# A change to a kernel

A Trainium2 kernel in Tile. Each change is traced through the code before it is run; then its result is given, and at the end why.

## The inputs

From the reference program:

~~~python
kernel_name = 'mk_recurrent_d1_jaxref_r8_0770d9'
_drawn_inputs = setup_inputs
def setup_inputs(seed: int=0):
    np.random.seed(seed)
    _w = jnp.asarray
    def _L0_attn_setup():
        import jax, jax.numpy as jnp
        import numpy as np
        K_FACTOR = 0.5
        key = jax.random.key(seed)
        k1, k2, k3, k4 = jax.random.split(key, 4)
        B, S, H, I = (1, 256, 512, 1376)
        x = jax.random.normal(k1, (B, S, H), dtype=jnp.float32)
        w_gate = jax.random.normal(k2, (I, H), dtype=jnp.float32) * 0.02
        w_up = jax.random.normal(k3, (I, H), dtype=jnp.float32) * 0.02
        w_down = jax.random.normal(k4, (H, I), dtype=jnp.float32) * 0.02
        return {'x': x, 'w_gate': w_gate, 'w_up': w_up, 'w_down': w_down}
    _L0_attn_in = _L0_attn_setup()
    def _L0_ffn_setup():
        import jax, jax.numpy as jnp
        import numpy as np
        DIM = 512
        INTER = 128
        E = 16
        GROUPS = 4
        LIM = 2
        K = 2
        SHARED_INTER = 2 * INTER
        SCALE = 1.0
        key = jax.random.key(seed)
        ks = jax.random.split(key, 16)
        def n(k, shape, s=0.02):
            return jax.random.normal(k, shape, jnp.float32) * s
        return {'x': jax.random.normal(ks[0], (1, 256, DIM), jnp.float32), 'router_w': n(ks[1], (DIM, E)), 'router_b': n(ks[2], (E,)), 'router_bias': n(ks[3], (E,), 1.0), 'ew1': n(ks[4], (E, DIM, INTER)), 'eb1': n(ks[5], (E, INTER)), 'ew2': n(ks[6], (E, DIM, INTER)), 'eb2': n(ks[7], (E, INTER)), 'ew3': n(ks[8], (E, INTER, DIM)), 'eb3': n(ks[9], (E, DIM)), 'sw1': n(ks[10], (DIM, SHARED_INTER)), 'sb1': n(ks[11], (SHARED_INTER,)), 'sw2': n(ks[12], (DIM, SHARED_INTER)), 'sb2': n(ks[13], (SHARED_INTER,)), 'sw3': n(ks[14], (SHARED_INTER, DIM)), 'sb3': n(ks[15], (DIM,))}
    _L0_ffn_in = _L0_ffn_setup()
    _d = {'L0_attn_x': _L0_attn_in['x'], 'L0_attn_w_gate': _L0_attn_in['w_gate'], 'L0_attn_w_up': _L0_attn_in['w_up'], 'L0_attn_w_down': _L0_attn_in['w_down'], 'L0_ffn_router_w': _L0_ffn_in['router_w'], 'L0_ffn_router_b': _L0_ffn_in['router_b'], 'L0_ffn_router_bias': _L0_ffn_in['router_bias'], 'L0_ffn_ew1': _L0_ffn_in['ew1'], 'L0_ffn_eb1': _L0_ffn_in['eb1'], 'L0_ffn_ew2': _L0_ffn_in['ew2'], 'L0_ffn_eb2': _L0_ffn_in['eb2'], 'L0_ffn_ew3': _L0_ffn_in['ew3'], 'L0_ffn_eb3': _L0_ffn_in['eb3'], 'L0_ffn_sw1': _L0_ffn_in['sw1'], 'L0_ffn_sb1': _L0_ffn_in['sb1'], 'L0_ffn_sw2': _L0_ffn_in['sw2'], 'L0_ffn_sb2': _L0_ffn_in['sb2'], 'L0_ffn_sw3': _L0_ffn_in['sw3'], 'L0_ffn_sb3': _L0_ffn_in['sb3']}
    _x0 = _d['L0_attn_x']
    _d['L0_attn_x'] = jax.random.normal(jax.random.fold_in(jax.random.key(seed), 1), (4, 256, 512), dtype=_x0.dtype)
    del _x0
    return _d
def setup_inputs(seed=0):
    import zlib
    import numpy as np
    out = dict(_drawn_inputs(seed))
    spreads = {}
    factors = {}
    for name, (base, spread) in spreads.items():
        noise = np.random.default_rng([zlib.crc32(name.encode()), seed]).standard_normal(out[name].shape)
        drawn = base * np.exp(spread * noise) if base else spread * noise
        out[name] = jnp.asarray(drawn.astype(out[name].dtype))
    for name, factor in factors.items():
        out[name] = (out[name] * factor).astype(out[name].dtype)
    return out
~~~

## The kernel

This version passes the check below. Parts that the changes do not touch are left out, as marked.

~~~python
from contextlib import ExitStack
import concourse.bass as bass
import concourse.tile as tile
from concourse import mybir
from concourse.bass import ts
from concourse.masks import make_identity
from concourse._compat import with_exitstack
F32 = mybir.dt.float32
F16 = mybir.dt.float16
BF16 = mybir.dt.bfloat16
I32 = mybir.dt.int32
AF = mybir.ActivationFunctionType
# ... lines 13 to 16 left out
P = 128
H = 512
HC = H // P
I = 1376
IC = (I + P - 1) // P
K_DROP = I // 2
N_TOK = 1024
HALF = 512
TPH = HALF // P
E = 16
NG = 4
EPG = E // NG
NCH = E + 2
EPS = 1e-5
NEG = -3.0e38
COLS = [(0, 512), (512, 512), (1024, I - 1024)]
AIM = K_DROP + 3.5
C0 = 0.78
DENS = 0.6135
NEAR = 3.6**2
GAINS = (1.0, 1.0, 0.5, 0.5, 0.5)
ROW_BUFS = 4
X_BUFS = 4
WA = 4 * N_TOK + 14 * P
SLOTS = 2
# ... lines 42 to 48 stand in the diff
    ctx: ExitStack,
    tc: tile.TileContext,
    x: bass.AP,
    wg: bass.AP,
    wu: bass.AP,
    wd: bass.AP,
    wexp: bass.AP,
    bcols: bass.AP,
    b3: bass.AP,
    rw: bass.AP,
    rb: bass.AP,
    rbias: bass.AP,
    out: bass.AP,
):
    nc = tc.nc
    const = ctx.enter_context(tc.tile_pool(name="const", bufs=1))
    big = ctx.enter_context(tc.tile_pool(name="big", bufs=1))
    rows = ctx.enter_context(tc.tile_pool(name="rows", bufs=1))
    work = ctx.enter_context(tc.tile_pool(name="work", bufs=2))
    small = ctx.enter_context(tc.tile_pool(name="small", bufs=2))
    route = ctx.enter_context(tc.tile_pool(name="route", bufs=1))
    dram = ctx.enter_context(tc.tile_pool(name="dram", bufs=2, space=DRAM))
    ps = ctx.enter_context(tc.tile_pool(name="ps", bufs=4, space=PSUM))
    ps_y = ctx.enter_context(tc.tile_pool(name="ps_y", bufs=4, space=PSUM))
    def psum(name):
        return ps.tile([P, 512], F32, tag="mm", name=name)
    NT = N_TOK // P
    x_sb = big.tile([P, NT, H], F32, tag="x", name="x_sb")
    for t in range(NT):
        nc.sync.dma_start(x_sb[:, t, :], x[ts(t, P), :])
    wg_sb = big.tile([P, HC, I], F32, tag="wg", name="wg_sb")
    for c in range(HC):
        nc.sync.dma_start(wg_sb[:, c, :], wg[ts(c, P), :])
    rw_sb = const.tile([P, HC, E], F32, tag="rw", name="rw_sb")
    nc.gpsimd.dma_start(rw_sb, rw)
    rb_sb = const.tile([P, E], F32, tag="rb", name="rb_sb")
    nc.gpsimd.dma_start(rb_sb, rb.partition_broadcast(P))
# ... lines 86 to 89 left out
    b3_sb = const.tile([E + 1, H], F32, tag="b3", name="b3_sb")
    nc.gpsimd.dma_start(b3_sb, b3)
    wu_sb = big.tile([P, HC, I], F32, tag="wu", name="wu_sb")
    wd_sb = big.tile([P, IC, H], F32, tag="wd", name="wd_sb")
    def load_down_weights():
        for c in range(HC):
            nc.gpsimd.dma_start(wu_sb[:, c, :], wu[ts(c, P), :])
# ... lines 97 to 111 left out
    xnT = big.tile([P, HC, N_TOK], F32, tag="xnT", name="xnT")
    mv = const.tile([P, NT, 2], F32, tag="mv", name="mv")
    rstd = const.tile([P, NT], F32, tag="rstd", name="rstd")
    def layernorm(half):
# ... lines 116 to 120 left out
        r = rstd[:, t0 : t0 + TPH]
# ... lines 122 to 125 left out
        nc.scalar.activation(sd, var, AF.Sqrt, bias=eps_sb)
# ... lines 127 to 131 left out
        nc.vector.tensor_scalar(q, q, -0.5, 1.5, ALU.mult, ALU.add)
# ... lines 133 to 165 left out
    def router(half):
# ... lines 167 to 178 left out
        lg = route.tile([P, TPH, E], F32, tag="lg", name=f"lg{half}")
# ... lines 180 to 218 left out
    def gate_proj(t):
        s = rows.tile([P, I], F32, tag="s", name=f"s{t}", bufs=5)
        a = rows.tile([P, I], F32, tag="a", name=f"a{t}", bufs=4)
        for lo, n in COLS:
            pz = psum(f"pz{t}_{lo}")
# ... lines 224 to 236 left out
    class Search:
        def __init__(self, tiles, on_act, name):
            self.tiles, self.on_act, self.name = tiles, on_act, name
            self.cand = small.tile([P, len(tiles)], I32, tag=f"cand{on_act}", name=f"cand{name}")
            nc.vector.memset(self.cand.bitcast(F32), 2.0)
            self.bit = 30
        def count(self, i, cnt, c):
            junk = work.tile([P, I], BF16, tag="junk_d", name=f"jd{self.name}_{i}", bufs=1)
            nc.vector.tensor_scalar(
                junk, self.tiles[i], c, None, ALU.is_lt, ALU.add, accum_out=cnt
            )
        def step(self):
# ... lines 249 to 253 left out
            cnt = small.tile([P, n], F32, tag=f"cnt{self.on_act}", name=f"cnt{self.name}_{b}")
            cf = self.cand.bitcast(F32)
            for i in range(n):
                if self.on_act:
                    junk = work.tile([P, I], BF16, tag="junk_a", name=f"ja{self.name}_{b}_{i}", bufs=1)
                    nc.scalar.activation(
# ... lines 260 to 262 left out
                        bias=cf[:, i : i + 1],
                        scale=-1.0,
                        accum_out=cnt[:, i : i + 1],
# ... lines 266 to 277 left out
        def finish(self):
# ... lines 279 to 281 left out
            if self.on_act:
                one = small.tile([P, n], I32, tag="one", name=f"one{self.name}")
# ... lines 284 to 286 left out
                cnt = small.tile([P, n], F32, tag="cntx", name=f"cntx{self.name}")
# ... lines 288 to 293 left out
    def drop_smallest(t, s, a, thr):
        junk = work.tile([P, I], BF16, tag="junk_d", name=f"jl{t}", bufs=1)
        below = small.tile([P, 1], F32, tag="below", name=f"below{t}")
        nc.vector.tensor_scalar(junk, a, thr, None, ALU.is_lt, ALU.add, accum_out=below)
# ... lines 298 to 399 left out
    S, A = {}, {}
# ... lines 401 to 443 left out
):
    nc = tc.nc
    NT = N_TOK // P
    NP = NT // 2
    const = ctx.enter_context(tc.tile_pool(name="const", bufs=1))
    big = ctx.enter_context(tc.tile_pool(name="big", bufs=1))
    rows = ctx.enter_context(tc.tile_pool(name="rows", bufs=1))
    work = ctx.enter_context(tc.tile_pool(name="work", bufs=2))
    small = ctx.enter_context(tc.tile_pool(name="small", bufs=2))
    route = ctx.enter_context(tc.tile_pool(name="route", bufs=1))
# ... lines 454 to 457 left out
    def load_x(t, again=""):
        xt = work.tile([P, H], F32, tag="x", name=f"x{again}{t}", bufs=X_BUFS)
        nc.sync.dma_start(xt, x[ts(t, P), :])
        return xt
    wg_sb = big.tile([P, HC * GW], F32, tag="wA", name="wg_sb").rearrange("p (c n) -> p c n", c=HC)
    wg_v = wg.rearrange("(c p) n -> p c n", p=P)
    GQ = GW // 4
    UQ = I // 4
    def load_wg(q):
        hi = min((q + 1) * GQ, I)
        nc.sync.dma_start(wg_sb[:, :, q * GQ : hi], wg_v[:, :, q * GQ : hi])
    X = {0: load_x(0)}
    load_wg(0)
    X[NP] = load_x(NP)
# ... lines 472 to 475 left out
    for t in (1, NP + 1):
        X[t] = load_x(t)
    zeros = work.tile([P, HALF], F32, tag="m", name="zeros")
# ... lines 479 to 484 left out
    nc.scalar.activation(zeros[:, :1], zeros[:, :1], AF.Silu)
    ident = const.tile([P, P], F32, tag="ident", name="ident")
    make_identity(nc, ident)
    rb_sb = const.tile([P, E], F32, tag="rb", name="rb_sb")
    nc.gpsimd.dma_start(rb_sb, rb.partition_broadcast(P))
# ... lines 490 to 495 left out
    def iota(n, step, base, mult, name):
        v = const.tile([P, n], F32, tag=name, name=name)
        nc.gpsimd.iota(
            v, [[step, n]], base=base, channel_multiplier=mult, allow_small_or_imprecise_dtypes=True
# ... lines 500 to 505 left out
    xs = big.tile([P, 7, 2, HALF], F32, tag="xs", name="xs")
    mv = const.tile([P, NP, 2, 2], F32, tag="mv", name="mv")
    rstd = const.tile([P, NP, 2], F32, tag="rstd", name="rstd")
    def stats(j, k):
        st = small.tile([P, 6], F32, tag="st", name=f"st{j}_{k}")
        nc.vector.bn_stats(st, X[j + NP * k])
        nc.vector.bn_aggr(mv[:, j, k, :], st)
    def scale(j, k, n):
        r = rstd[:, j, k : k + n]
        ve = small.tile([P, n], F32, tag="ve", name=f"ve{j}_{k}")
        nc.vector.tensor_single_scalar(ve, mv[:, j, k : k + n, 1], EPS, ALU.add)
        ri = r.bitcast(I32)
        nc.vector.tensor_single_scalar(ri, ve.bitcast(I32), 1, ALU.logical_shift_right)
        nc.vector.tensor_scalar(ri, ri, -1.0, float(0x5F3759DF), ALU.mult, ALU.add)
        q = small.tile([P, n], F32, tag="q", name=f"q{j}_{k}")
        for _ in range(3):
            nc.vector.tensor_mul(q, r, r)
            nc.vector.tensor_mul(q, q, ve)
            nc.vector.tensor_scalar(q, q, -0.5, 1.5, ALU.mult, ALU.add)
            nc.vector.tensor_mul(r, r, q)
    def centred(j, k, scaled=True):
        xn = work.tile([P, H], F32, tag="xn", name=f"xn{j + NP * k}")
        mean = mv[:, j, k, 0:1]
        if scaled:
            nc.vector.tensor_scalar(
                xn, X[j + NP * k], mean, rstd[:, j, k : k + 1], ALU.subtract, ALU.mult
            )
        else:
            nc.vector.tensor_scalar(xn, X[j + NP * k], mean, None, ALU.subtract)
        return xn
    def turn(j, k, xn):
        pt = psum(f"pt{j + NP * k}")
        for c in range(HC):
            nc.tensor.transpose(pt[:, ts(c, P)], xn[:, ts(c, P)], ident)
        nc.scalar.copy(
            xs[:, 2 * k : 2 * k + 2, :, ts(j, P)],
            pt.rearrange("p (b c n) -> p b c n", b=2, c=2),
        )
    def sums(j):
        def blk(b):
            return xs[:, b, :, ts(j, P)]
        nc.vector.tensor_add(blk(S1), blk(A21), blk(A22))
# ... lines 548 to 558 stand in the diff
            return psum(f"p{which}{self.name}")[:, : self.n]
        def copy(self, which):
            v = work.tile([P, HALF], F32, tag=which, name=f"{which}{self.name}")[:, : self.n]
            nc.scalar.copy(v, self.al)
            return v
        def m1(self):
            self.al = self.acc("al")
            self.mm(self.al, A11, "b11", True)
            self.m = self.copy("m")
        def m6(self):
            self.mm(self.al, S2, "t2", False)
            self.u = self.copy("u")
        def m7(self):
            self.be = self.acc("be")
            self.mm(self.be, S3, "b12", True)
        def m5(self):
            self.mm(self.al, S1, "t1", False)
            self.v = self.copy("v")
        def c22(self):
            self.out22()
        def m2(self):
            self.de = self.acc("de")
            self.mm(self.de, A12, "b21", True)
            self.out11()
        def m3(self):
            self.mm(self.al, S4, "b22", False)
            self.out12()
# ... lines 586 to 591 stand in the diff
        for i, (a, b) in enumerate(terms):
            nc.tensor.matmul(
                acc, a, b, start=first and i == 0, stop=i == len(terms) - 1,
                skip_group_check=not first,
            )
    def tsum(tag, n, name):
        return big.tile([P, GW], F32, tag=tag, name=name)[:, : 2 * n].rearrange(
            "p (c n) -> p c n", c=2
        )
    def blocks(w, n, names):
        d = {"b11": w[:, 0:2, :n], "b21": w[:, 2:4, :n], "b12": w[:, 0:2, n:], "b22": w[:, 2:4, n:]}
        for k in ("t1", "t2", "t4"):
            d[k] = tsum(k, n, f"{k}{names}")
        return d
    KEYS = ("b11", "b21", "b12", "b22", "t1", "t2", "t4")
    def sum_quarter(d, lo, n, eng):
        weight_sums(eng, *(d[k][:, :, lo : lo + n] for k in KEYS))
    lg = route.tile([P, NT, E], F32, tag="lg", name="lg")
    asum = const.tile([P, NT], F32, tag="asum", name="asum")
    S, A = {}, {}
    for j in range(NP):
        for k in range(2):
            S[j + NP * k] = rows.tile([P, GW], F32, tag=f"s{j}_{k}", name=f"s{j}_{k}")
    class Columns(Unit):
        def __init__(self, name, d, j, q, n, half):
            self.name, self.d, self.j, self.q, self.n = f"{name}{j}_{q}", d, j, q, n
            self.top, self.bot = S[j], S[j + NP]
            self.l, self.r = slice(q * n, (q + 1) * n), slice(half + q * n, half + (q + 1) * n)
        def mm(self, acc, blk, key, first):
            lo = self.q * self.n
            mul_acc(
                acc,
                [
                    (xs[:, blk, c, ts(self.j, P)], self.d[key][:, c, lo : lo + self.n])
# ... lines 626 to 629 left out
    class Gate(Columns):
        def out22(self):
            nc.vector.tensor_tensor(self.bot[:, self.r], self.be, self.v, ALU.add)
        def out11(self):
            nc.vector.tensor_tensor(self.top[:, self.l], self.de, self.m, ALU.add)
        def out12(self):
            hi = min(self.r.stop, I)
            n = hi - self.r.start
            nc.scalar.activation(self.top[:, self.r.start : hi], self.al[:, :n], AF.Silu)
            if hi == I:
                nc.vector.tensor_tensor(lg[:, self.j, :], self.al[:, n:], rb_sb, ALU.add)
        def out21(self):
            nc.vector.tensor_tensor(self.bot[:, self.l], self.be, self.u, ALU.add)
            if self.q:
                nc.vector.tensor_tensor(lg[:, self.j + NP, :], self.bot[:, I:], rb_sb, ALU.add)
        def done(self):
            if self.q:
                half = GW // 2
                nc.scalar.activation(self.top[:, :half], self.top[:, :half], AF.Silu)
                nc.scalar.activation(self.bot[:, :I], self.bot[:, :I], AF.Silu)
    def gate_plain(t, q):
        n, j, k = GQ, t % NP, t // NP
        pz = psum(f"pz{t}_{q}")[:, :n]
        mul_acc(
            pz,
            [
                (xs[:, 2 * k + c // 2, c % 2, ts(j, P)], wg_sb[:, c, q * n : (q + 1) * n])
                for c in range(HC)
            ],
            True,
        )
        hi = min((q + 1) * n, I)
# ... lines 662 to 674 stand in the diff
            t = j + NP * k
            A[t] = rows.tile([P, I], F32, tag="row", name=f"a{t}", bufs=ROW_BUFS)
            nc.scalar.activation(
                A[t], S[t][:, :I], AF.Abs, accum_out=asum[:, 2 * j + k : 2 * j + k + 1]
            )
            yield
    def search(j):
        n, t0 = 2, 2 * j
        a = [A[j], A[j + NP]]
        def col(name, m=n):
# ... lines 685 to 729 stand in the diff
        def b8(ap):
            return ap.unsqueeze(2).to_broadcast([P, n, 8])
        hit = small.tile([P, n, 8], F32, tag="hit", name=f"hit{j}")
        nc.vector.tensor_tensor(
            hit, iota8.unsqueeze(1).to_broadcast([P, n, 8]), b8(cnt), ALU.is_equal
        )
        nc.vector.tensor_mul(hit, hit, v)
        thr = col("thr")
        nc.vector.tensor_reduce(thr, hit, AX.X, ALU.add)
        nc.vector.tensor_tensor(hit, v, b8(thr), ALU.is_gt)
        over = col("over")
        nc.vector.tensor_reduce(over, hit, AX.X, ALU.add)
        nc.vector.scalar_tensor_tensor(over, over, float(K_DROP), cnt, ALU.add, ALU.is_equal)
        nc.vector.scalar_tensor_tensor(over, thr, 0.0, over, ALU.is_gt, ALU.mult)
        nc.vector.tensor_scalar(bad[:, t0 : t0 + n], over, -1.0, 1.0, ALU.mult, ALU.add)
        yield
        for i in range(n):
            s = S[j + NP * i][:, :I]
            nc.vector.scalar_tensor_tensor(
                s, a[i], thr[:, i : i + 1], s, ALU.is_gt, ALU.mult
            )
            yield
    def bc(ap, n):
        return ap.unsqueeze(2).to_broadcast([P, NT, n])
    def top2(v, n, tag):
        w = order[:, E - n :].unsqueeze(1).to_broadcast([P, NT, n])
        marks = []
        for step in range(2):
            m = route.tile([P, NT], F32, tag="tm", name=f"tm{tag}{step}")
            nc.vector.tensor_reduce(m, v, AX.X, ALU.max)
            yield
            pr = route.tile([P, NT, n], F32, tag=f"pr{n}", name=f"pr{tag}{step}")
            nc.vector.tensor_tensor(pr, v, bc(m, n), ALU.is_equal)
            nc.vector.tensor_tensor(pr, pr, w, ALU.mult)
            f = route.tile([P, NT], F32, tag="tf", name=f"tf{tag}{step}")
            nc.vector.tensor_reduce(f, pr, AX.X, ALU.max)
            oh = route.tile([P, NT, n], F32, tag=f"oh{n}_{step}", name=f"oh{tag}{step}")
            nc.vector.tensor_tensor(oh, pr, bc(f, n), ALU.is_equal)
            marks.append(oh)
            yield
            if step == 0:
                v2 = route.tile([P, NT, n], F32, tag="lg" if n == E else f"v2{n}", name=f"v2{tag}")
                nc.vector.scalar_tensor_tensor(v2, oh, NEG, v, ALU.mult, ALU.add)
                v = v2
        both = route.tile([P, NT, n], F32, tag=f"both{n}", name=f"both{tag}")
        nc.vector.tensor_add(both, marks[0], marks[1])
        return both
    def scores():
        mx = route.tile([P, NT], F32, tag="mx", name="mx")
        nc.vector.tensor_reduce(mx, lg, AX.X, ALU.max)
        nc.vector.tensor_tensor(lg, lg, bc(mx, E), ALU.subtract)
        sc = route.tile([P, NT, E], F32, tag="sc", name="sc")
        nc.scalar.activation(sc, lg, AF.Exp)
        yield
        yield
        sm = route.tile([P, NT], F32, tag="sm", name="sm")
        nc.vector.tensor_reduce(sm, sc, AX.X, ALU.add)
        nc.vector.reciprocal(sm, sm)
        nc.vector.tensor_tensor(sc, sc, bc(sm, E), ALU.mult)
        nc.vector.tensor_tensor(
            sc, sc, rbias_sb.unsqueeze(1).to_broadcast([P, NT, E]), ALU.add
        )
        return sc
    slots, mix, routed_w = [], [], []
# ... lines 794 to 799 left out
    def routing():
        sc = yield from scores()
        yield
        gm = route.tile([P, NT, NG], F32, tag="gm", name="gm")
        nc.vector.tensor_reduce(
            gm, sc.rearrange("p t (g e) -> p t g e", g=NG), AX.X, ALU.max
        )
        keep = yield from top2(gm, NG, "g")
        nc.vector.tensor_scalar(keep, keep, -1.0, -NEG, ALU.add, ALU.mult)
        mk = route.tile([P, NT, E], F32, tag="mk", name="mk")
        nc.vector.tensor_tensor(
            mk.rearrange("p t (g e) -> p (t g) e", g=NG),
            sc.rearrange("p t (g e) -> p (t g) e", g=NG),
            keep.rearrange("p t g -> p (t g)").unsqueeze(2).to_broadcast([P, NT * NG, EPG]),
            ALU.add,
        )
        yield
        both = yield from top2(mk, E, "e")
        for _ in range(3):
            yield
        pc = psum("pc")
        nc.tensor.matmul(
            pc[:, : NT * E], ones, both.rearrange("p t e -> p (t e)"), start=True, stop=True
        )
        yield
        yield
        use = route.tile([P, E], F32, tag="use", name="use")
        nc.vector.tensor_reduce(
            use, pc[:, : NT * E].rearrange("p (t e) -> p e t", t=NT), AX.X, ALU.add
        )
        nc.vector.scalar_tensor_tensor(use, use, 0.0, order, ALU.is_gt, ALU.mult)
        first = route.tile([P, 8], F32, tag="first", name="first")
        nc.vector.max(first, use)
        nc.vector.tensor_single_scalar(
            bad[:, NT : NT + 1], first[:, SLOTS : SLOTS + 1], 0.0, ALU.is_gt
        )
        back = route.tile([P, SLOTS], F32, tag="back", name="back")
        nc.vector.tensor_single_scalar(back, first[:, :SLOTS], -3.0 * P, ALU.mult)
# ... lines 838 to 841 left out
        nc.vector.tensor_scalar(
            grow, first[:, :SLOTS], -1.0, expid[:, 0:1], ALU.mult, ALU.add
        )
        for j in range(SLOTS):
            w = w12(f"r{j}")
            for k in range(2):
                fetch(w[:, ts(k, H)], w_rows, wrow[:, j, k : k + 1])
            routed_w.append(w)
        for j in range(SLOTS):
            b3r = work.tile([P, H], F32, tag="xn", name=f"b3r{j}")
            fetch(b3r, b3, grow[:, j : j + 1])
            b = route.tile([P, 2], F32, tag=f"bs{j}", name=f"bs{j}")
            gs = route.tile([P, NT], F32, tag=f"gs{j}", name=f"gs{j}")
            slots.append((wrow[:, j, 2:3], b))
            mix.append((gs, b3r))
        yield
        gates = both
        nc.vector.tensor_mul(gates, both, sc)
        for j in range(SLOTS):
            mark = route.tile([P, E], F32, tag="mark", name=f"mark{j}")
            nc.vector.tensor_scalar(mark, use, first[:, j : j + 1], None, ALU.is_equal)
            for k in range(2):
                tmp = route.tile([P, E], F32, tag="btmp", name=f"btmp{j}{k}")
                nc.vector.scalar_tensor_tensor(
                    tmp, bcols_sb[:, k * NCH : k * NCH + E], 1.0, mark, ALU.mult, ALU.mult,
                    accum_out=slots[j][1][:, k : k + 1],
                )
            pick = route.tile([P, NT, E], F32, tag="mk", name=f"pick{j}")
            nc.vector.tensor_tensor(
                pick, gates, mark.unsqueeze(1).to_broadcast([P, NT, E]), ALU.mult
            )
            nc.vector.tensor_reduce(mix[j][0], pick, AX.X, ALU.add)
            yield
    class Up(Columns):
        def times(self, s, acc, part):
            nc.vector.tensor_tensor(part, acc, part, ALU.add)
            nc.gpsimd.tensor_tensor(s, s, part, ALU.mult)
        def out22(self):
            self.times(self.bot[:, self.r], self.be, self.v)
        def out11(self):
            self.times(self.top[:, self.l], self.de, self.m)
        def out12(self):
            s = self.top[:, self.r]
            nc.vector.tensor_mul(s, s, self.al)
        def out21(self):
            self.times(self.bot[:, self.l], self.be, self.u)
    class Expert(Unit):
        n = HALF
        def __init__(self, name, w, b1, b2, i):
            self.name, self.b1, self.b2, self.i = name, b1, b2, i
            at = {"b12": 0, "b22": 1, "b11": 2, "b21": 3, "t1": 4, "t2": 5, "t4": 6}
            self.d = {
                k: w[:, 2 * P * i : 2 * P * (i + 1)].rearrange("p (c n) -> p c n", c=2)
                for k, i in at.items()
            }
        def prepare(self):
            weight_sums(nc.vector, *(self.d[k] for k in KEYS))
        def mm(self, acc, blk, key, first):
            mul_acc(acc, [(self.d[key][:, c, :], xs[:, blk, c, :]) for c in range(2)], first)
# ... lines 901 to 911 stand in the diff
            nc.vector.tensor_mul(self.hb, self.hb, self.u)
    def experts_out(t, g, ex):
        def down_expert(name, which):
# ... lines 915 to 924 stand in the diff
        for j, (gs, b3r) in enumerate(mix):
            py = down_expert(f"r{j}", ex[2 + j : 3 + j])
            nc.vector.scalar_tensor_tensor(g, py, gs[:, t : t + 1], g, ALU.mult, ALU.add)
            yield
        nc.scalar.activation(g, g, AF.Silu)
    def turn_product(t, sT):
        s = S[t]
        for c0 in range(0, IC, 4):
            n = min(4, IC - c0)
            pt = psum(f"ps{t}_{c0}")
            for c in range(c0, c0 + n):
                w = min(P, I - c * P)
                nc.tensor.transpose(pt[:w, ts(c - c0, P)], s[:, c * P : c * P + w], ident)
# ... lines 938 to 942 left out
            if full < n:
                w = I - (c0 + full) * P
                nc.scalar.copy(sT[:w, c0 + full, :], pt[:w, ts(full, P)])
    def finish(t, g, sT, xt, pieces=1):
        for k in range(pieces):
            cols = ts(k, H // pieces)
            po = psum(f"po{t}_{k}")[:, : H // pieces]
            terms = []
            for c in range(IC):
                w = min(P, I - c * P)
                terms.append((sT[:w, c, :], wd_sb[:w, c, cols]))
            mul_acc(po, terms, True)
            nc.vector.tensor_mul(g[:, cols], po, g[:, cols])
            add = nc.gpsimd if pieces == 1 else nc.vector
# ... lines 957 to 981 stand in the diff
    warm(256)
    scale(0, 0, 1)
    gate_plain(0, 0)
    stats(0, 1)
# ... lines 986 to 995 stand in the diff
    for i in range(2):
        nc.sync.dma_start(shared_w[i][:, : 2 * H], wexp[E + i, :, : 2 * H])
    wu_sb = big.tile([P, IC * H], F32, tag="wB", name="wu_sb")[:, : HC * I].rearrange(
        "p (c n) -> p c n", c=HC
# ... lines 1000 to 1026 stand in the diff
        b1, b2 = bcols_sb[:, e : e + 1], bcols_sb[:, NCH + e : NCH + e + 1]
        shared.append(Expert(f"s{i}", shared_w[i], b1, b2, i))
    routed, hid, w3, b3s, du = [], [], [], [], {}
    def make_routed(i):
        b = slots[i][1]
# ... lines 1032 to 1043 stand in the diff
    plan += [up(j, q) for j in range(2, NP) for q in range(2)]
    end = PERIOD * len(plan)
# ... lines 1046 to 1062 stand in the diff
        moe = big.tile([P, HC * GW], F32, tag="wA", name="moe")
        hid.extend(moe[:, ts(i, N_TOK)] for i in range(4))
        for i in range(2):
            w3.append(moe[:, 4 * N_TOK + i * H : 4 * N_TOK + (i + 1) * H])
            nc.sync.dma_start(w3[i], wexp[E + i, :, 2 * H :])
        du.update(blocks(wu_sb, I // 2, "u"))
# ... lines 1069 to 1076 stand in the diff
    def fetch_w3():
        w = w12("w3")
        for i in range(SLOTS):
            w3.append(w[:, ts(i, H)])
            fetch(w3[2 + i], w_rows, slots[i][0])
        b3s.append(w[:, 2 * H : 3 * H])
        nc.sync.dma_start(b3s[0], b3[E].partition_broadcast(P))
    at(r_at + 13, fetch_w3)
    tiles = [j + NP * k for j in range(NP) for k in range(2)]
# ... lines 1086 to 1100 stand in the diff
            share, make = plan[slot // PERIOD]
            lines[slot] = make()
        for begun, unit in list(lines.items()):
            for part, k in AT.items():
                if begun + k == slot:
# ... lines 1106 to 1116 stand in the diff
        nc.sync.dma_start(
            wd_sb[:, c0:c1, :], wd[c0 * P : c1 * P, :].rearrange("(c p) h -> p c h", p=P)
        )
    nc.sync.dma_start(wd_sb[: I - full * P, full, :], wd[full * P :, :])
    flat = big.tile([P, 7, 2, HALF], F32, tag="xs", name="sT").rearrange("p b c n -> p (b c n)")
    sT = [
        flat[:, i * IC * P : (i + 1) * IC * P].rearrange("p (c n) -> p c n", c=IC)
        for i in range(5)
# ... lines 1125 to 1131 stand in the diff
            turn_product(tiles[i + 1], sT[(i + 1) % len(sT)])
        if i + 3 < NT:
            again[tiles[i + 3]] = load_x(tiles[i + 3], "r")
# ... lines 1135 to 1145 stand in the diff
def swiglu_topk_gated_by_moe_kernel(
    tc: tile.TileContext,
    x: bass.AP,
    wg: bass.AP,
    wu: bass.AP,
    wd: bass.AP,
    wexp: bass.AP,
    bcols: bass.AP,
    b3: bass.AP,
    rw: bass.AP,
    rb: bass.AP,
    rbias: bass.AP,
    out: bass.AP,
):
    nc = tc.nc
    args = (x, wg, wu, wd, wexp, bcols, b3, rw, rb, rbias, out)
    with ExitStack() as keep:
        pool = keep.enter_context(tc.tile_pool(name="flag", bufs=1))
# ... lines 1164 to 1168 left out
def _layout(inputs):
    import numpy as np
    a = {k: np.asarray(v) for k, v in inputs.items()}
    def experts(routed, shared):
        sh = shared.reshape(H, 2, P).transpose(1, 0, 2)
        w = np.concatenate([routed, sh], 0)
        return w.reshape(NCH, HC, P, P).transpose(0, 2, 1, 3).reshape(NCH, P, H)
    w3 = np.concatenate([a["L0_ffn_ew3"], a["L0_ffn_sw3"].reshape(2, P, H)], 0)
    wexp = np.concatenate(
        [
            experts(a["L0_ffn_ew1"], a["L0_ffn_sw1"]),
            experts(a["L0_ffn_ew2"], a["L0_ffn_sw2"]),
            w3,
# ... lines 1182 to 1193 left out
    arrays = {
        "x": a["L0_attn_x"].reshape(N_TOK, H),
# ... lines 1196 to 1206 left out
def kernel(**inputs):
    import concourse.bacc as _bacc
    import concourse.tile as _tile
    from concourse import mybir as _mybir
    from concourse.bass_utils import run_bass_kernel_spmd as _run
    nc = _bacc.Bacc("TRN2", target_bir_lowering=False, num_devices=1)
    arrays, args = {}, []
    for name, a in _layout(inputs).items():
        arrays[f"in_{name}_dram"] = a
        args.append(
            nc.dram_tensor(f"in_{name}_dram", a.shape, _mybir.dt.from_np(a.dtype), kind="ExternalInput").ap()
        )
    args.append(nc.dram_tensor("out_0_dram", (N_TOK, H), F32, kind="ExternalOutput").ap())
# ... lines 1220 to 1223 left out
~~~

## The check

Each version is built for the chip and then run in the instruction-level simulator with its race detector on. The run must end, and the outputs must be finite and agree with the reference within bounds. A version can fail by a data race, a semaphore race, a deadlock, NaN or inf, wrong values, a read of memory that it has not written, or a refusal by the build. The simulator fills memory that was never written with NaN and refuses most reads of bytes that still belong to an earlier tile. Tile gives a tile its slot at its first write; tiles of one tag take their slots in the order in which the code first writes them, while other ready work may be reordered; a deadlock over slots is found when the kernel is built. The race detector takes semaphore waits and drains, with what follows from them, as order. Queue order serves between TensorE's matmuls and transposes, except in the row-tile case below; on another engine it does not order a compute instruction's write after an earlier compute instruction's read, whatever the distance. It also counts as data races, when nothing orders them, two engines on one PSUM bank and 32-partition quadrant, reads included; two matmuls from different row tiles of one tiling mode into one bank and quadrant; and two Pool instructions in which different Q7 cores both read or both write the same 16 partitions, the cores being counted from each operand's start partition. A wait on an engine's compute instruction covers its earlier compute instructions. Most reads of SBUF or PSUM bytes last written under another tensor's name are refused, padding included.

## Change 1, to the kernel above

~~~diff
--- before.py
+++ after.py
@@ -42,7 +42,7 @@
 GW = I + E
 A11, A12, A21, A22, S1, S2, S4 = range(7)
 S3 = A21
-AT = {"m1": 0, "m6": 3, "m7": 4, "m5": 6, "c22": 7, "m2": 8, "m3": 9, "m4": 12, "done": 13}
+AT = {"m1": 0, "m6": 3, "m7": 4, "m5": 6, "c22": 7, "m2": 8, "m3": 9, "more": 11, "m4": 12, "done": 13}
 PERIOD = 7
 @with_exitstack
 def general_path(
@@ -548,11 +548,9 @@
         nc.vector.tensor_sub(blk(S2), blk(S1), blk(A11))
         nc.vector.tensor_sub(blk(S3), blk(A11), blk(A21))
         nc.vector.tensor_sub(blk(S4), blk(A12), blk(S2))
-    def weight_sums(eng, b11, b21, b12, b22, t1, t2, t4):
-        eng.tensor_sub(t1, b12, b11)
-        eng.tensor_sub(t2, b22, t1)
-        eng.tensor_sub(t4, b21, t2)
-        eng.tensor_sub(b12, b22, b12)
+    def weight_sums(eng, b11, b21, b12, b22, t1, t2, t4, since=0, upto=4):
+        for v, a, b in ((t1, b12, b11), (t2, b22, t1), (t4, b21, t2), (b12, b22, b12))[since:upto]:
+            eng.tensor_sub(v, a, b)
     class Unit:
         wide = HALF
         def acc(self, which):
@@ -586,6 +584,8 @@
         def m4(self):
             self.mm(self.be, A22, "t4", False)
             self.out21()
+        def more(self):
+            pass
         def done(self):
             pass
     def mul_acc(acc, terms, first):
@@ -662,13 +662,14 @@
         w = hi - q * n
         r = rstd[:, 0, 0:1] if t == 0 else 1.0
         nc.scalar.activation(S[t][:, q * n : hi], pz[:, :w], AF.Silu, scale=r)
-        if hi == I:
-            if t == 0:
-                nc.vector.scalar_tensor_tensor(
-                    lg[:, t, :], pz[:, w:], r, rb_sb, ALU.mult, ALU.add
-                )
-            else:
-                nc.vector.tensor_tensor(lg[:, t, :], pz[:, w:], rb_sb, ALU.add)
+        return pz[:, w:]
+    def logits(t, z):
+        if t == 0:
+            nc.vector.scalar_tensor_tensor(
+                lg[:, t, :], z, rstd[:, 0, 0:1], rb_sb, ALU.mult, ALU.add
+            )
+        else:
+            nc.vector.tensor_tensor(lg[:, t, :], z, rb_sb, ALU.add)
     bad = const.tile([P, NT + 1], F32, tag="bad", name="bad")
     def absolute(j):
         for k in range(2):
@@ -685,45 +686,41 @@
             return small.tile([P, m], F32, tag=name, name=f"{name}{j}")
         total = asum[:, t0 : t0 + n]
         c = col("c")
-        nc.vector.tensor_single_scalar(c, total, C0 / I, ALU.mult)
+        nc.gpsimd.tensor_single_scalar(c, total, C0 / I, ALU.mult)
         slope = small.tile([P, len(GAINS), n], F32, tag="slope", name=f"slope{j}")
         for k, gain in enumerate(GAINS):
-            nc.vector.tensor_single_scalar(
+            nc.gpsimd.tensor_single_scalar(
                 slope[:, k, :], total, -gain / (DENS * I * I), ALU.mult
             )
         yield
         d, m = col("d"), col("m_")
+        def count(i, to, name):
+            junk = work.tile([P, I], BF16, tag="junk", name=f"{name}{j}_{i}", bufs=1)
+            nc.scalar.activation(
+                junk, a[i], AF.Sign, bias=c[:, i : i + 1], scale=-1.0, accum_out=to[:, i : i + 1]
+            )
         for k in range(len(GAINS)):
-            junk = work.tile([P, I], BF16, tag="junk", name=f"ja{j}_{k}", bufs=1)
-            nc.scalar.activation(
-                junk, a[0], AF.Sign, bias=c[:, 0:1], scale=-1.0, accum_out=d[:, 0:1]
-            )
-            junk = rows.tile([P, I], F32, tag="w", name=f"jd{j}_{k}")
-            nc.vector.tensor_scalar(
-                junk, a[1], c[:, 1:2], None, ALU.is_lt, ALU.add, accum_out=d[:, 1:2]
-            )
+            for i in range(n):
+                count(i, d, f"j{k}_")
+                yield
             yield
+            nc.gpsimd.tensor_scalar(d, d, 0.5, I / 2 - AIM, ALU.mult, ALU.add)
+            nc.gpsimd.tensor_mul(m, d, d)
+            nc.gpsimd.tensor_scalar(m, m, -NEAR, 0.0, ALU.add, ALU.max)
+            nc.gpsimd.tensor_single_scalar(m, m, 1.0, ALU.min)
+            nc.gpsimd.tensor_mul(m, m, slope[:, k, :])
+            nc.gpsimd.tensor_mul(d, d, m)
+            nc.gpsimd.tensor_add(c, c, d)
             yield
-            nc.vector.tensor_scalar(d[:, 0:1], d[:, 0:1], 0.5, I / 2 - AIM, ALU.mult, ALU.add)
-            nc.vector.tensor_single_scalar(d[:, 1:2], d[:, 1:2], -AIM, ALU.add)
-            nc.vector.tensor_mul(m, d, d)
-            nc.vector.scalar_tensor_tensor(m, m, NEAR, slope[:, k, :], ALU.is_gt, ALU.mult)
-            nc.vector.tensor_mul(d, d, m)
-            nc.vector.tensor_add(c, c, d)
             yield
         cnt = col("cnt")
         v = small.tile([P, n, 8], F32, tag="v", name=f"v8{j}")
         for i in range(n):
-            junk = work.tile([P, I], BF16, tag="junk", name=f"jc{j}_{i}", bufs=1)
-            nc.scalar.activation(
-                junk, a[i], AF.Sign, bias=c[:, i : i + 1], scale=-1.0,
-                accum_out=cnt[:, i : i + 1],
-            )
+            count(i, cnt, "jc")
             w = rows.tile([P, I], F32, tag="w", name=f"w{j}_{i}")
             nc.vector.scalar_tensor_tensor(
                 w, a[i], c[:, i : i + 1], a[i], ALU.is_lt, ALU.mult
             )
-            yield
             nc.vector.max(v[:, i, :], w)
             yield
         nc.vector.tensor_scalar(cnt, cnt, 0.5, I / 2, ALU.mult, ALU.add)
@@ -901,11 +898,12 @@
         def out22(self):
             self.ht, self.hb = hid[self.i][:, :HALF], hid[self.i][:, HALF:]
             nc.vector.tensor_tensor(self.v, self.be, self.v, ALU.add)
-            nc.scalar.activation(self.hb, self.v, AF.Silu, bias=self.b1)
         def out11(self):
             nc.vector.scalar_tensor_tensor(self.m, self.de, self.b2, self.m, ALU.add, ALU.add)
         def out12(self):
             nc.scalar.activation(self.ht, self.al, AF.Silu, bias=self.b1)
+            nc.scalar.activation(self.hb, self.v, AF.Silu, bias=self.b1)
+        def more(self):
             nc.vector.tensor_mul(self.ht, self.ht, self.m)
         def out21(self):
             nc.vector.scalar_tensor_tensor(self.u, self.be, self.b2, self.u, ALU.add, ALU.add)
@@ -915,10 +913,6 @@
             py = psum(f"py{name}{t}")
             mul_acc(py, [(h[:, ts(t, P)], w) for w, h in which], True)
             return py
-        acc = b3s[0]
-        for gs, b3r in mix:
-            nc.vector.scalar_tensor_tensor(g, b3r, gs[:, t : t + 1], acc, ALU.mult, ALU.add)
-            acc = g
         py = down_expert("s", ex[:2])
         nc.vector.tensor_add(g, g, py)
         yield
@@ -957,25 +951,28 @@
             add.tensor_tensor(g[:, cols], g[:, cols], xt[:, cols], ALU.add)
             nc.sync.dma_start(out[ts(t, P), cols], g[:, cols])
     class Filler:
-        def __init__(self):
-            self.jobs, self.credit = [], 0.0
+        def __init__(self, *lanes):
+            self.lanes, self.credit = [list(v) for v in lanes], 0.0
         def one(self):
-            while self.jobs:
-                try:
-                    next(self.jobs[0])
-                    return
-                except StopIteration:
-                    self.jobs.pop(0)
+            for lane in self.lanes:
+                while lane:
+                    try:
+                        next(lane[0])
+                        self.lanes.remove(lane)
+                        self.lanes.append(lane)
+                        return True
+                    except StopIteration:
+                        lane.pop(0)
+            return False
         def draw(self, share):
             self.credit += share
             while self.credit >= 1:
                 self.credit -= 1
                 self.one()
         def rest(self):
-            while self.jobs:
-                self.one()
+            while self.one():
+                pass
     V, G = nc.vector, nc.gpsimd
-    filler = Filler()
     dg = blocks(wg_sb, GW // 2, "g")
     stats(0, 0)
     turn(0, 0, centred(0, 0, scaled=False))
@@ -986,10 +983,21 @@
     scale(0, 1, 1)
     x4n = centred(0, 1)
     gate_plain(0, 2)
+    gate_plain(0, 1)
     turn(0, 1, x4n)
     x0n = centred(0, 0)
-    X[2] = load_x(2)
-    X[NP + 2] = load_x(NP + 2)
+    for t in (2, NP + 2):
+        X[t] = load_x(t)
+    q0 = [dg[k][:, :, :GQ] for k in KEYS]
+    weight_sums(V, *q0, upto=3)
+    gate_plain(NP, 0)
+    gate_plain(NP, 2)
+    z0 = gate_plain(0, 3)
+    turn(0, 0, x0n)
+    stats(1, 0)
+    stats(1, 1)
+    scale(1, 0, 2)
+    x1n, x5n = centred(1, 0), centred(1, 1)
     def w12(name):
         return big.tile([P, 7 * 2 * P], F32, tag="w12", name=f"w12_{name}", bufs=2)
     shared_w = [w12("s0"), w12("s1")]
@@ -1000,27 +1008,20 @@
     )
     for c in range(HC):
         nc.sync.dma_start(wu_sb[:, c, :], wu[ts(c, P), :])
-    gate_plain(NP, 0)
-    q0 = [dg[k][:, :, :GQ] for k in KEYS]
-    q1 = [dg[k][:, :, GQ:] for k in KEYS]
-    gate_plain(0, 1)
-    gate_plain(NP, 2)
-    weight_sums(V, *q0)
-    gate_plain(0, 3)
-    turn(0, 0, x0n)
-    stats(1, 0)
-    stats(1, 1)
-    scale(1, 0, 2)
-    xa, xb = centred(1, 0), centred(1, 1)
-    gate_plain(NP, 1)
-    turn(1, 0, xa)
-    turn(1, 1, xb)
-    gate_plain(NP, 3)
-    weight_sums(G, *q1)
-    sums(1)
-    sums(0)
     for t in (3, NP + 3):
         X[t] = load_x(t)
+    gate_plain(NP, 1)
+    turn(1, 0, x1n)
+    turn(1, 1, x5n)
+    weight_sums(V, *q0, since=3)
+    stats(2, 0)
+    stats(2, 1)
+    sums(1)
+    z4 = gate_plain(NP, 3)
+    scale(2, 0, 2)
+    weight_sums(G, *(dg[k][:, :, GQ:] for k in KEYS))
+    logits(0, z0)
+    x2n = {k: centred(2, k) for k in range(2)}
     shared = []
     for i in range(2):
         e = E + i
@@ -1032,12 +1033,16 @@
         routed.append(Expert(f"r{i}", routed_w[i], b[:, 0:1], b[:, 1:2], 2 + i))
         routed[i].prepare()
     def gate(j, q):
-        return 0.35, lambda: Gate("g", dg, j, q, GQ, GW // 2)
+        return 0.4, lambda: Gate("g", dg, j, q, GQ, GW // 2)
     def up(j, q):
-        return 0.9, lambda: Up("u", du, j, q, UQ, I // 2)
+        def make():
+            while not {j, j + NP} <= A.keys():
+                filler.one()
+            return Up("u", du, j, q, UQ, I // 2)
+        return 1.0, make
     plan = [gate(j, q) for j in range(1, NP) for q in range(2)]
     g_end = PERIOD * len(plan)
-    plan += [(1.0, lambda: shared[0]), (1.0, lambda: shared[1])]
+    plan += [(0.6, lambda: shared[0]), (0.6, lambda: shared[1])]
     plan += [up(j, q) for j in range(2) for q in range(2)]
     r_at = PERIOD * len(plan)
     plan += [(1.0, lambda: routed[0]), (1.0, lambda: routed[1])]
@@ -1046,17 +1051,19 @@
     hooks = {}
     def at(slot, fn, *args):
         hooks.setdefault(slot, []).append((fn, args))
-    def bring(j, slot):
-        got = {}
-        at(slot, stats, j, 0)
-        at(slot + 1, stats, j, 1)
-        at(slot + 2, scale, j, 0, 2)
-        for k in range(2):
-            at(slot + 4 + k, lambda k=k: got.update({k: centred(j, k)}))
-            at(slot + 6 + k, lambda k=k: turn(j, k, got[k]))
-        at(slot + 8, sums, j)
-    bring(2, 2)
-    bring(3, 16)
+    at(1, logits, NP, z4)
+    at(4, turn, 2, 0, x2n[0])
+    at(5, turn, 2, 1, x2n[1])
+    at(8, sums, 2)
+    x3n = {}
+    at(3, stats, 3, 0)
+    at(4, stats, 3, 1)
+    at(6, scale, 3, 0, 2)
+    for k in range(2):
+        at(10 + k, lambda k=k: x3n.update({k: centred(3, k)}))
+        at(15 + k, lambda k=k: turn(3, k, x3n[k]))
+    at(18, sums, 3)
+    at(24, sums, 0)
     at(g_end - 4, shared[0].prepare)
     at(g_end + 2, shared[1].prepare)
     def after_gate():
@@ -1069,8 +1076,8 @@
         for q in range(2):
             sum_quarter(du, q * UQ, UQ, G)
     at(g_end + 6, after_gate)
-    way = Filler()
-    at(g_end + 6, way.jobs.append, routing())
+    way = Filler([])
+    at(g_end + 6, way.lanes[0].append, routing())
     at(r_at - 5, way.rest)
     at(r_at - 4, make_routed, 0)
     at(r_at + 2, make_routed, 1)
@@ -1086,15 +1093,31 @@
     place, y, again = [], {}, {}
     ahead = 4
     def begin_y():
+        w = w12("y")
+        place.extend(w[:, ts(i, H)] for i in range(3))
+    def more_y():
         for k in ("t1", "t2", "t4"):
-            w = big.tile([P, GW], F32, tag=k, name=f"{k}y")
-            place.extend([w[:, :H], w[:, GW // 2 : GW // 2 + H]])
+            place.append(big.tile([P, GW], F32, tag=k, name=f"{k}y")[:, :H])
+    def experts_base(i):
+        t = tiles[i]
+        y[t] = place[i % 6]
+        acc = b3s[0]
+        for gs, b3r in mix:
+            nc.vector.scalar_tensor_tensor(
+                y[t], b3r, gs[:, t : t + 1], acc, ALU.mult, ALU.add
+            )
+            acc = y[t]
     def experts(i):
-        t = tiles[i]
-        y[t] = place[i % len(place)]
-        yield from experts_out(t, y[t], list(zip(w3, hid)))
+        yield from experts_out(tiles[i], y[tiles[i]], list(zip(w3, hid)))
+    at(r_at + 20, begin_y)
+    for i in range(3):
+        at(end - 14 + 4 * i, experts_base, i)
     at(end - 20, lambda: [again.update({t: load_x(t, "r")}) for t in tiles[:3]])
-    filler.jobs += [absolute(0), search(0), absolute(1), search(1), absolute(2), absolute(3)]
+    def search_job(j):
+        yield from absolute(j)
+        yield from search(j)
+    filler = Filler([search_job(0), search_job(2)])
+    at(24, filler.lanes.append, [search_job(1), search_job(3)])
     lines = {}
     for slot in range(end + AT["done"] - PERIOD + 1):
         if slot % PERIOD == 0 and slot < end:
@@ -1106,11 +1129,9 @@
                     getattr(unit, part)()
         for fn, args in hooks.get(slot, []):
             fn(*args)
-        if slot == r_at + PERIOD:
-            filler.jobs += [search(2), search(3)]
         way.one()
         filler.draw(share)
-    begin_y()
+    more_y()
     wd_sb = big.tile([P, IC * H], F32, tag="wB", name="wd_sb").rearrange("p (c n) -> p c n", c=IC)
     full = I // P
     for c0, c1 in ((0, 4), (4, 8), (8, full)):
@@ -1125,7 +1146,9 @@
     ]
     for i in range(ahead):
         for _ in experts(i):
-            filler.one()
+            filler.draw(0.3)
+        if i + 3 < 6:
+            experts_base(i + 3)
     turn_product(tiles[0], sT[0])
     for i, t in enumerate(tiles):
         if i + 1 < NT:
@@ -1135,11 +1158,14 @@
         finish(t, y[t], sT[i % len(sT)], again[t], pieces=2 if i == NT - 1 else 1)
         if i + ahead < NT:
             for _ in experts(i + ahead):
-                filler.draw(2)
-        if i == NT - 3:
+                filler.draw(3)
+            if i + 6 < NT:
+                experts_base(i + 6)
+        if i == NT - 4:
             filler.rest()
             worst = small.tile([P, 1], F32, tag="worst", name="worst")
             nc.vector.tensor_reduce(worst, bad, AX.X, ALU.add)
+        if i == NT - 2:
             pf = psum("pf")
             nc.tensor.matmul(pf[:1, :1], worst, ones[:, 0:1], start=True, stop=True)
             nc.vector.tensor_single_scalar(flag[:1, :], pf[:1, :1], 0.0, ALU.is_gt)
~~~

### Trace

1. The diff in order.
 - `AT` gains `"more": 11`.
 - `weight_sums` gets `since`/`upto`; `Unit` gets `more`.
 - `gate_plain` returns `pz[:, w:]`; `logits(t, z)` reads it later (PSUM tag of `psum`, `lg`).
 - `search`: small arithmetic moves to GpSimd; both counts use ACT `Sign` into `junk`; yields are redistributed.
 - `Expert`: Silu of `v` moves to `out12`, the multiply of `ht` to `more`.
 - `experts_out` loses its base sum; `experts_base` takes it.
 - `Filler` becomes round-robin lanes.
 - Prologue and hooks are reordered (`xn`, `x`, `xs`, `t1/t2/t4`).
 - `place` becomes `w12("y")` plus three tiles of `t1`, `t2`, `t4`.
 - The final `filler.rest`, `worst` and `pf` move.

2. `weight_sums` overwrites `b12` in its fourth entry. With GW = 1392, GQ = 348, n = 696, the q0 part of `b12` is columns 696..1043, quarter 2 of `wg_sb`. Can a plain gate read it after the overwrite? `gate_plain(0, 2)` and `gate_plain(NP, 2)` both stand before `weight_sums(V, *q0, since=3)`. The `upto=3` call writes only t1, t2, t4. The GpSimd call covers quarters 1 and 3 and follows `z4 = gate_plain(NP, 3)` and `gate_plain(NP, 1)`. All raw reads precede, and Tile orders the write after them.

3. Tile 0 is first transposed unscaled, and `gate_plain(0, q)` applies `rstd` afterwards. Does the scaled `turn(0, 0, x0n)` come too early? The code order is (0,0), (0,2), (0,1), (0,3), then the turn. `turn(0, 1, x4n)` precedes every `gate_plain(NP, ...)`. Closed.

4. `xn` has two slots. First writes run: unscaled 0, x4n, x0n, x1n, x5n, x2n[0], x2n[1], x3n[0], x3n[1], later b3r0, b3r1. x1n needs x4n's slot, and `turn(0, 1, x4n)` stands earlier. x5n needs x0n's, turned just before. The x2n pair needs `turn(1, 0, x1n)` and `turn(1, 1, x5n)`, both earlier. x3n at slots 10 and 11 follows the turns at 4 and 5. No cycle arises. For `x` with four slots, X[2] and X[6] follow `x0n` and `x4n`; X[3] and X[7] follow x1n and x5n.

5. `sums` overwrites A21 by S3. `sums(0)` runs at slot 24, after all plain gates; its first consumers are the shared expert (slot 42) and Up 0 (slot 56). `sums(2)` at 8 follows the turns at 4 and 5 and precedes gate j=2 at slot 14. `sums(3)` at 18 follows 15 and 16 and precedes slot 28. `sums(1)` is in the prologue.

6. `pz[:, w:]`: for q = 3, hi = 1376, w = 332, giving 16 columns, the E logits. For q < 3, w = 348 = n, an empty slice that is never an operand. Whether forming an empty slice is refused is builder behaviour not printed here, so it stays as a small residue. Does holding z0 starve PSUM? After z0 come turn(0,0), (NP,1), turn(1,0), turn(1,1), (NP,3), five more tiles, before `logits(0, z0)`. The pool's size line is left out; eight banks hold six tiles. z4 is read at slot 1, after one `al`.

7. `Expert`: `v` is finished at slot +7 and read by the Silu at +9. `ht` is written at +9 and multiplied by `m` at +11. `m` was completed in `out11` at +8. `hb` is written at +9, before `out21` multiplies at +12. Is `m` overwritten? Its tag in `work` has two slots; the next units copy at +7 and +14, while the last read is +11. Closed by those numbers.

8. Values: `d*0.5 + I/2 - AIM` leaves half-integers such as 3.5 or 4.5 absent ties; squares 12.25 and 20.25 less 12.96, clipped to [0,1], give 0 and 1, the same as `is_gt` NEAR. Column 1 now uses Sign too, so the common 0.5 and I/2 are right. Pool writes `c` and ACT reads it as bias; the access is tracked and Tile places the wait.

9. Does every mask land before `turn_product` reads S? One job yields 2 + 1 + 5·5 + 2 + 1 + 2 = 33 times; four jobs make 132. g_end = 42, r_at = 84, end = 126, and the loop has 133 slots. Draws: 42·0.4 = 16.8, 14·0.6 = 8.4, 77·1.0, about 102. Slots 0..23 give 9 to lane 0 alone, then the lanes alternate. The prologue experts add 12·0.3 = 3.6, making 105: lane 0 about 57, lane 1 about 48. Search 0 (33 in lane 0) and search 1 (33 in lane 1) are complete before `turn_product(tiles[0])`. Search 2 needs lane 0 at 66, which is total 9 + 113 = 122.

10. Trips: i = 0 and i = 1 each draw 9, reaching 114 and then about 123; i = 2 draws 9 more, about 132. Tile 2 is turned at i = 3, so search 2 is in. Tile 6 is turned at i = 4. `rest` at i = 4 finishes anything of search 3 before tile 3 is turned at i = 5. Every mask therefore precedes its reader.

11. Must `absolute(j)` follow the gate and precede Up? Job 1 starts at slot 24; gate j=1 ends at 20. Job 2 begins after 33 lane-0 draws, well past slot 34. Job 3 likewise is past 48. `make` draws until A holds both tiles, so Up's multiply comes later; the mask and the up product then commute. `row` has four slots: A0, A4, A1, A5, then A2, A6 after job 0 and A3, A7 after job 1, each in the same lane. `c`, `d`, `slope` and `v` have two slots for two live searches, with the same succession.

12. `Filler`: `lanes.remove(lane)` runs just before `return`, so the loop is not continued on a mutated list. `way` starts with one empty lane, into which routing is appended.

13. `w12` order: s0, s1, r0, r1, w3, y. y needs r1's slot: routed[1] starts at 91 and its last matmul is at 103; the first base is at 112. w3 at 97 follows routed[0]'s last matmul at 96. Width is 1792, and three places use 1536. Bases 0..2 come at 112, 116, 120, after b3s at 97 and `mix`. Bases 3, 4, 5 follow experts 0, 1, 2, after `more_y`; the `t` tiles' last Up reads are at slot 131. Base 6 reuses place 0 after `finish` of tiles[0] in the same trip, so the output DMA's read is tracked. experts(6) comes at i = 2, later.

14. `worst` reads `bad` after `rest`, with routing's column already written; `pf` follows at i = 6.

15. No certain fault was met. The riskiest new access is `turn_product` on tile 2 reading an S whose mask is drawn from shared credits; draw 122 of about 132 before i = 3 closes it. The residue is the empty slice and the unseen PSUM count. The forecast is a pass.

Verdict before the run: it passes the check (chance of passing: 85 in 100).

### Result

The version passed the check. It also gave the right result on a Trainium2 chip.

## Why change 1 passed

A near version deadlocked:

~~~text
DeadlockException: Deadlock detected!
Tile w12_w3_1154 (needed by I-1161, InstDMACopy from kernel.py::1086) is waiting for a slot of tag 'w12' of pool 'big' (bufs=2); all of that tag's slots are held by w12_r0_870, w12_r1_877.
Tile w1_0_1046 (needed by I-1047, InstTensorScalarPtr from kernel.py::720) is waiting for a slot of tag 'w' of pool 'rows' (bufs=1); all of that tag's slots are held by w0_0_1036.
If the tiles on a line above must be live at the same time, raise bufs= for their tag or give some of them another tag.
  line 1240, in kernel: with _tile.TileContext(nc) as tc:
~~~

From that version to this one (the hunks that bear on the fault; 6 others are left out):

~~~diff
--- before.py
+++ after.py
@@ -721,5 +722,4 @@
                 w, a[i], c[:, i : i + 1], a[i], ALU.is_lt, ALU.mult
             )
-            yield
             nc.vector.max(v[:, i, :], w)
             yield
@@ -1113,5 +1117,6 @@
         yield from absolute(j)
         yield from search(j)
-    filler = Filler([search_job(0), search_job(2)], [search_job(1), search_job(3)])
+    filler = Filler([search_job(0), search_job(2)])
+    at(24, filler.lanes.append, [search_job(1), search_job(3)])
     lines = {}
     for slot in range(end + AT["done"] - PERIOD + 1):
~~~

The easiest break is tag `w`: `rows` has `bufs=1`, and the change lets two searches alternate. In the near version `w0_0` was written, a `yield` followed, and `nc.vector.max(v[:, i, :], w)` came only at lane 0's next turn. Both lanes began together there, so lane 1 reached the write of `w1_0` in between.

The message shows this: `w1_0` waits for tag 'w', "held by w0_0". Its release needs the later `max`, which likely sits behind the stalled write on VectorE; the message does not name that reader. The line on `w12_w3`, with slots held by `w12_r0` and `w12_r1`, is likely a consequence: the routed experts that free those slots also need VectorE.

This version drops that `yield`, so the write and the `max` run inside one `next(lane[0])` and no other lane's write can fall between. It also starts the second lane only at `at(24, filler.lanes.append, ...)`. That leaves lane 0 about nine steps ahead, which by this version's counts would also keep the two lanes' uses of `w` apart; dropping the `yield` keeps them apart whatever the counts.

The earlier kernel had the same `yield`; its one job list ran searches one after another, which protected it. That first writes go in code order comes from the check, and the single slot from the message; that the slot is released after the last reader is inferred from the two.

The trace in hindsight. The recounts agree: 33 yields per job, 133 slots, about 102 draws in the loop, draw 122 for search 2, and `w12` uses at 96/97 and 103/112.

The deciding place was missed. Step 11 lists `row`, `c`, `d`, `slope` and `v` for two live searches, but not the one-slot `w`; step 15 then names the mask schedule as the riskiest access. The mask count is sound, but it is not where the near version failed.

Step 6 rested on the left-out pool line. The result settles that the PSUM slots suffice with `z0` held and that the unused empty slices are accepted.

To carry over. When a change lets generator jobs that ran in sequence alternate, look at each tag with one slot: no `yield` may stand between a tile's first write and its last read if another job can write that tag in between and a fixed order keeps the read behind that write on its engine.
